# A change to a kernel

A Trainium2 kernel in raw Bass. Each change is traced through the code before it is run; then its result is given, and at the end why.

## The inputs

From the reference program:

~~~python
kernel_name = 'mk_adaln_ffn_d1_seqx_r2_032373'
_drawn_inputs = setup_inputs
def setup_inputs(seed: int=0):
    np.random.seed(seed)
    _w = jnp.asarray
    def _rec_inputs():
        import jax
        import jax.numpy as jnp
        _rk = jax.random.key(seed)
        x = -0.000125 + 0.9999 * jax.random.normal(jax.random.fold_in(_rk, 1), (2, 2048, 512), jnp.float32)
        _lenS = 2048 - jax.random.randint(jax.random.fold_in(_rk, 7), (2,), 0, max(1, 2048 // 4) + 1, jnp.int32)
        _lenS2 = 2048 - jax.random.randint(jax.random.fold_in(_rk, 8), (2,), 0, max(1, 2048 // 4) + 1, jnp.int32)
        cond_1024 = jax.random.uniform(jax.random.fold_in(_rk, 11), (2, 512), jnp.float32, 0.0, 0.999927)
        return (x, cond_1024)
    x, cond_1024 = _rec_inputs()
    def _L0_cond_setup():
        import jax, jax.numpy as jnp
        import numpy as np
        DT = 0.001
        key = jax.random.key(seed)
        k1, k2 = jax.random.split(key)
        inputs = jax.random.normal(k1, (16, 1024, 512), dtype=jnp.float32)
        initial_state = jax.random.uniform(k2, (16, 512), dtype=jnp.float32)
        return {'inputs': inputs, 'initial_state': initial_state}
    _L0_cond_all = _L0_cond_setup()
    _L0_cond_in = {k: v for k, v in _L0_cond_all.items() if k in ()}
    del _L0_cond_all
    def _L0_ffn_setup():
        import jax, jax.numpy as jnp
        import numpy as np
        B, S, D = (4, 1024, 512)
        N_EXPERTS, EXPERT_SIZE = (16, 128)
        WIDTH = N_EXPERTS * EXPERT_SIZE
        key = jax.random.key(seed)
        k_x, k_w1, k_w2, k_g = jax.random.split(key, 4)
        x = jax.random.normal(k_x, (B, S, D), dtype=jnp.float32)
        w1 = jax.random.normal(k_w1, (D, WIDTH), dtype=jnp.float32) / np.sqrt(D).astype(np.float32)
        b1 = jnp.zeros((WIDTH,), dtype=jnp.float32)
        w2 = jax.random.normal(k_w2, (WIDTH, D), dtype=jnp.float32) / np.sqrt(WIDTH).astype(np.float32)
        b2 = jnp.zeros((D,), dtype=jnp.float32)
        return {'x': x, 'w1': w1, 'b1': b1, 'w2': w2, 'b2': b2}
    _L0_ffn_all = _L0_ffn_setup()
    _L0_ffn_in = {k: v for k, v in _L0_ffn_all.items() if k in ('w1', 'b1', 'w2', 'b2')}
    del _L0_ffn_all
    return {'x': x, 'cond_1024': cond_1024, 'L0_ffn_w1': _L0_ffn_in['w1'], 'L0_ffn_b1': _L0_ffn_in['b1'], 'L0_ffn_w2': _L0_ffn_in['w2'], 'L0_ffn_b2': _L0_ffn_in['b2']}
def setup_inputs(seed=0):
    import zlib
    import numpy as np
    out = dict(_drawn_inputs(seed))
    spreads = {'L0_ffn_b1': (0.0, 0.8), 'L0_ffn_b2': (0.0, 0.8)}
    factors = {}
    for name, (base, spread) in spreads.items():
        noise = np.random.default_rng([zlib.crc32(name.encode()), seed]).standard_normal(out[name].shape)
        drawn = base * np.exp(spread * noise) if base else spread * noise
        out[name] = jnp.asarray(drawn.astype(out[name].dtype))
    for name, factor in factors.items():
        out[name] = (out[name] * factor).astype(out[name].dtype)
    return out
~~~

## The kernel

This version passes the check below. Parts that the changes do not touch are left out, as marked.

~~~python
from contextlib import ExitStack
import numpy as np
import concourse.bass as bass
from concourse import mybir
ALU = mybir.AluOpType
ACT = mybir.ActivationFunctionType
AXIS = mybir.AxisListType
F32 = mybir.dt.float32
BF16 = mybir.dt.bfloat16
I32 = mybir.dt.int32
P = 128
DT = 0.001
PER_DT = float(np.float32(1.0 / float(np.float32(DT))))
def spike_ffn(nc, x, x_turned, cond, cond_cols, w1, w_pairs, b1_cols, b2, out):
    B, S, D = x.shape
    F = w1.shape[1]
    BLK = S // P
    DC = D // P
    FC = F // P
    NE = B * DC
    ROWS = B * S
    XQ = 4
    TQ = BLK // XQ
    XH = 8
    TH = BLK // XH
    WQ = 4
    STRIP = 32
    STRIPS = P // STRIP
    BY_HAND = 9
    WARM = 8
    FAR = 4.0 * ROWS
    NOT_FIRST = 1024.0
    assert BLK == 16 and D == 512 and B == 2 and F == 2048
    x_blk = x.rearrange("b (p t) d -> b p t d", t=BLK)
    out_blk = out.rearrange("b (p t) d -> b p t d", t=BLK)
    out_rows = out.rearrange("b s d -> (b s) d")
    x_rows = x.rearrange("b s d -> (b s) d")
    x_sixteen = x_turned.rearrange("b d (k t) -> (b d k) t", t=BLK)
    def piece(q):
        return slice(q * TQ, (q + 1) * TQ)
    with ExitStack() as ctx:
        def sb(name, shape, dt=F32):
            return ctx.enter_context(nc.sbuf_tensor(name, shape, dt))
        def sem(name):
            return ctx.enter_context(nc.semaphore(name))
        def psum(name):
            return ctx.enter_context(nc.psum_tensor(name, [P, 512], F32))
# ... lines 48 to 51 left out
        total = [sb(f"total{b}", [P, D]) for b in range(B)]
        block_sum = sb("block_sum", [P, B, DC, P + 1])
        under = [sb(f"under{b}", [P, DC, P]) for b in range(B)]
        idle_part = sb("idle_part", [P, D])
        idle_base = sb("idle_base", [P, D])
        idle_row = sb("idle_row", [P, D])
        b2_row = sb("b2_row", [P, D])
        weigh = sb("weigh", [P, 7 * P], BF16)
        same = sb("same", [P, D], BF16)
        hot = sb("hot", [P, NE, P])
        spk_t = sb("spk_t", [P, DC, P])
        ident = sb("ident", [P, P])
        upper = sb("upper", [P, P])
        up_to = sb("up_to", [P, P])
        ones = sb("ones", [P, P])
        token_keep = sb("token_keep", [P, DC * BLK], BF16)
        b1_col = sb("b1_col", [P, FC])
        relu_b1 = sb("relu_b1", [P, FC])
        minus_relu_b1 = sb("minus_relu_b1", [P, FC])
# ... lines 71 to 98 left out
        token = sb("token", [P, NE])
        met = sb("met", [P, NE])
        is_first = sb("is_first", [P, NE])
        leads = sb("leads", [P, NE])
# ... lines 103 to 143 left out
        ps_met = psum("ps_met")
# ... lines 145 to 147 left out
        ps_spread = [ps_met, ps_turn]
# ... lines 149 to 159 left out
        const_ready = sem("const_ready")
        ones_ready = sem("ones_ready")
        pool_step = sem("pool_step")
        dve_step = sem("dve_step")
# ... lines 164 to 174 left out
        sums_ready = sem("sums_ready")
        idle_part_cleared = sem("idle_part_cleared")
        b2_first_in = sem("b2_first_in")
        idle_part_ready = sem("idle_part_ready")
        sixteen_listed = sem("sixteen_listed")
        sixteen_got = [sem(f"sixteen_got{b}") for b in range(B)]
        token_ready = sem("token_ready")
        token_spread = sem("token_spread")
        met_counted = sem("met_counted")
        leads_ready = sem("leads_ready")
        leads_before = sem("leads_before")
        slot_ready = sem("slot_ready")
        hot_ready = sem("hot_ready")
        slots_found = sem("slots_found")
        singles_listed = sem("singles_listed")
        general_listed = sem("general_listed")
        general_got = sem("general_got")
        odd_ready = sem("odd_ready")
        checks_summed = sem("checks_summed")
        redo_ready = sem("redo_ready")
        strip_first_ready = sem("strip_first_ready")
        strips_summed = sem("strips_summed")
        strips_copied = sem("strips_copied")
        idle_summed = sem("idle_summed")
# ... lines 199 to 223 left out
        def over(ap, n):
            return ap.rearrange("p (t o) -> p t o", o=1).to_broadcast([P, ap.shape[1], n])
        def along(ap, m):
            return ap.rearrange("p (o k) -> p o k", o=1).to_broadcast([P, m, ap.shape[1]])
        def own(b):
            return slice(b * DC, (b + 1) * DC)
        def redo_count(eng):
            return eng.value_load(redo_i[0:1, 0:1], min_val=1, max_val=BLK + 1)
        block = ctx.enter_context(nc.Block())
        @block.sync
        def _(sp):
            def load_pair(m):
                sp.dma_start(w_sb[:, m, :, :], w_pairs[m * P:(m + 1) * P, :, :]).then_inc(w_in[m], 16)
            def load_x(h):
                b, half = h // XH, h % XH
                tokens = slice(half * TH, (half + 1) * TH)
                sp.dma_start(x_sb[b][:, tokens, :], x_blk[b, :, tokens, :]).then_inc(x_in[b][half], 16)
# ... lines 241 to 260 left out
            for m in range(11, FC):
                load_pair(m)
            sp.dma_start(b2_row[:, :], b2.rearrange("(o d) -> o d", o=1).to_broadcast([P, D])).then_inc(b2_in, 16)
            for i in range(WQ):
                part = slice(i * (F // WQ), (i + 1) * (F // WQ))
                sp.dma_start(w1_sb[:, :, part], w1.rearrange("(c p) f -> p c f", p=P)[:, :, part]).then_inc(w1_in[i], 16)
            def store_idle(b, q):
                sp.wait_ge(idle_added[b][q], 1)
                sp.dma_start(out_blk[b, :, piece(q), :], x_sb[b][:, piece(q), :]).then_inc(idle_stored[b], 16)
# ... lines 270 to 276 left out
        def _(pool):
            steps = [0]
            def chain(ins):
                steps[0] += 1
                ins.then_inc(pool_step, 1)
                pool.wait_ge(pool_step, steps[0])
            chain(pool.memset(ones[:, :], 1.0))
            pool.sem_inc(ones_ready, 1)
            chain(pool.memset(ident[:, :], 0.0))
            chain(pool.memset(weigh[:, :], NOT_FIRST))
            pool.iota(part_i[:, :], pattern=[[1, 1]], base=0, channel_multiplier=1).then_inc(const_ready, 1)
            pool.iota(slot_i[:, :], pattern=[[1, P]], base=1, channel_multiplier=0).then_inc(const_ready, 1)
            pool.iota(sixteen_i[:, :], pattern=[[P * P, NE]], base=0, channel_multiplier=P).then_inc(const_ready, 1)
            pool.affine_select(out=up_to[:, :], in_=ones[:, :], compare_op=ALU.is_ge, fill=0.0, base=0,
                               pattern=[[1, P]], channel_multiplier=-1).then_inc(const_ready, 1)
            pool.wait_ge(first_columns_ready, 1)
            pool.affine_select(out=ident[:, :], in_=ident[:, :], compare_op=ALU.not_equal, fill=1.0, base=0,
                               pattern=[[-1, P]], channel_multiplier=1).then_inc(const_ready, 1)
            pool.affine_select(out=upper[:, :], in_=ones[:, :], compare_op=ALU.is_gt, fill=0.0, base=0,
                               pattern=[[1, P]], channel_multiplier=-1).then_inc(const_ready, 1)
            pool.affine_select(out=weigh[:, :], in_=weigh[:, :], compare_op=ALU.is_gt, fill=1.0, base=3 * P,
                               pattern=[[-1, 7 * P]], channel_multiplier=1).then_inc(const_ready, 1)
            last_row = pool.to_reg(ROWS - 1)
            for b in range(B):
                pool.wait_ge(sixteen_listed, b + 1)
                for c in range(DC):
                    col = b * DC + c
                    pool.indirect_dma_start(out=rates[:, col, :], out_offset=None, in_=x_sixteen,
                                            in_offset=bass.IndirectOffsetOnAxis(ap=sixteen_at[:, col:col + 1], axis=0)
                                            ).then_inc(sixteen_got[b], 16)
            def add_row(to, row):
                pool.indirect_dma_start(out=out_rows, out_offset=bass.IndirectOffsetOnAxis(ap=to, axis=0),
                                        in_=row, in_offset=None, bounds_check=last_row, oob_is_err=False,
                                        compute_op=ALU.add).then_inc(singles_scattered, 16)
            def add_idle(b, begin, end):
                for t in range(begin, end):
                    last = pool.tensor_tensor(x_sb[b][:, t, :], x_sb[b][:, t, :], idle_row[:, :], ALU.add)
                    if t % TQ == TQ - 1:
                        last.then_inc(idle_added[b][t // TQ], 1)
            pool.wait_ge(idle_copied, 1)
            pool.wait_ge(reading_psum, 1)
# ... lines 318 to 341 left out
            with pool.If(redo > 1):
                pool.wait_ge(singles_scattered, 16 * NE)
                pool.wait_ge(general_scattered, 16)
                pool.dma_start(own_init, cond.rearrange("(o b) d -> o b d", o=1).to_broadcast([P, B, D])).then_inc(
                    again_init_in, 16)
                for b in range(B):
                    with pool.Fori(1, redo) as tile:
# ... lines 349 to 355 left out
                        pool.indirect_dma_start(out=out_rows,
                                                out_offset=bass.IndirectOffsetOnAxis(ap=own_at_i[:, :], axis=0),
                                                in_=own_row, in_offset=None, bounds_check=last_row,
                                                oob_is_err=False).then_inc(again_scattered, 16)
                        pool.wait_ge(again_scattered, tile * 16 + b * BLK * 16)
                        pool.sem_inc(passed, 1)
# ... lines 362 to 364 left out
        def _(act):
            steps = [0]
            def chain(ins):
                steps[0] += 1
                ins.then_inc(act_step, 1)
                act.wait_ge(act_step, steps[0])
            act.dma_start(b1_col[:, :], b1_cols).then_inc(b1_in, 16)
            def table_chunk(m, part):
                act.wait_ge(w_in[m], 16)
                weights = table_hidden[:, m, part]
                chain(act.activation(weights, weights, ACT.Relu, bias=b1_col[:, m:m + 1], scale=PER_DT))
                act.activation(weights, weights, ACT.Identity, bias=minus_relu_b1[:, m:m + 1]).then_inc(table_hidden_ready, 1)
            def copy_sums(b):
                act.wait_ge(blocks_compared, b + 1)
                act.activation(block_sum[:, b, :, 1:P + 1], ps_turn[:, :].rearrange("p (c k) -> p c k", c=DC),
                               ACT.Copy).then_inc(sums_ready, 1)
            act.wait_ge(idle_part_cleared, 1)
            act.dma_start(idle_part[0:1, :], b2.rearrange("(o d) -> o d", o=1)).then_inc(b2_first_in, 16)
            act.wait_ge(b1_in, 16)
            act.activation(relu_b1[:, :], b1_col[:, :], ACT.Relu).then_inc(relu_b1_ready, 1)
            act.wait_ge(b1_ready, 1)
            for c in range(1, DC):
                table_chunk(0, slice(c * P, (c + 1) * P))
            for half in range(2):
                table_chunk(1, slice(half * 2 * P, (half + 1) * 2 * P))
            for m in range(2, FC):
                table_chunk(m, slice(0, D))
                if m == 6:
                    copy_sums(0)
                if m == 11:
                    copy_sums(1)
            act.wait_ge(strips_summed, 1)
            act.activation(idle_base[:, :], ps_idle[:, :], ACT.Copy).then_inc(strips_copied, 1)
            act.wait_ge(idle_summed, 1)
            act.activation(idle_row[:, :], ps_idle[:, :], ACT.Copy).then_inc(idle_copied, 1)
            def relu_hidden(m, summed, count, ready):
                act.wait_ge(summed, count)
                act.activation(hidden[m], ps_hidden[m % 2][:, 0:P], ACT.Relu,
                               bias=b1_col[:, m:m + 1], scale=PER_DT).then_inc(ready, 1)
            for m in range(FC):
                relu_hidden(m, hidden_summed, m + 1, hidden_ready)
                if 1 <= m <= DC:
                    act.activation(table_row[m - 1], ps_table[m - 1][:, :], ACT.Copy).then_inc(table_rows_ready, 1)
            act.wait_ge(redo_ready, 1)
            redo = redo_count(act)
            with act.If(redo > 1):
                for b in range(B):
                    with act.Fori(1, redo) as tile:
                        act.wait_ge(again_spk_turned, tile + b * BLK)
                        act.activation(spk_t[:, :, :], ps_small[:, :].rearrange("p (c k) -> p c k", c=DC),
                                       ACT.Copy).then_inc(again_spk_copied, 1)
# ... lines 416 to 422 left out
        def _(dve):
            steps = [0]
            def chain(ins):
                steps[0] += 1
                ins.then_inc(dve_step, 1)
                dve.wait_ge(dve_step, steps[0])
# ... lines 429 to 435 left out
            def first_columns():
                dve.wait_ge(b1_in, 16)
                dve.tensor_scalar(minus_relu_b1[:, :], b1_col[:, :], -1.0, 0.0, ALU.mult, ALU.min).then_inc(b1_ready, 1)
                dve.wait_ge(w_in[0], 16)
                weights = table_hidden[:, 0, 0:P]
                chain(dve.tensor_scalar(weights, weights, PER_DT, b1_col[:, 0:1], ALU.mult, ALU.add))
                dve.wait_ge(b1_ready, 1)
                dve.tensor_scalar(weights, weights, 0.0, minus_relu_b1[:, 0:1], ALU.max, ALU.add).then_inc(
                    first_columns_ready, 1)
            def idle_by_hand(m):
                if m == 0:
                    dve.wait_ge(relu_b1_ready, 1)
                    dve.wait_ge(b2_first_in, 16)
                dve.wait_ge(w_in[m] if m > 0 else w2_first_in, 16)
                step = dve.scalar_tensor_tensor(out=idle_part[:, :], in0=w2_sb[:, m, :], scalar=relu_b1[:, m:m + 1],
                                                in1=idle_part[:, :], op0=ALU.mult, op1=ALU.add)
                if m < BY_HAND - 1:
                    chain(step)
                else:
                    step.then_inc(idle_part_ready, 1)
            def rise_levels():
                dve.wait_ge(start_in, 16)
                chain(dve.tensor_copy(start_t[:, :, :], along(start_c[:, :], 2)))
                chain(dve.tensor_tensor(below[:, :, :], start_t[:, :, :], goal[:, :, :], ALU.subtract))
                chain(dve.tensor_tensor(below[:, :, :], below[:, :, :], half_ulp[:, :, :], ALU.add))
                dve.tensor_scalar(theta_p[:, :, :], below[:, :, :], -(1.0 - 2.0 ** -24), None, ALU.mult)
                chain(dve.tensor_scalar(theta_q[:, :, :], below[:, :, :], -1.0, None, ALU.mult))
                chain(dve.scalar_tensor_tensor(out=theta[:, :, :], in0=theta_q[:, :, :], scalar=2.0 ** -24 * (1 + 2.0 ** -10),
                                               in1=theta_q[:, :, :], op0=ALU.mult, op1=ALU.add))
                for guess in (theta_q, theta_p):
                    chain(dve.tensor_tensor(theta_c[:, :, :], guess[:, :, :], start_t[:, :, :], ALU.add))
                    chain(dve.tensor_tensor(theta_c[:, :, :], theta_c[:, :, :], goal[:, :, :], ALU.is_ge))
                    chain(dve.copy_predicated(theta[:, :, :], theta_c[:, :, :].bitcast(I32), guess[:, :, :]))
                chain(dve.tensor_scalar(theta_sum[:, :, :], theta[:, :, :], PER_DT, None, ALU.mult))
                chain(dve.tensor_scalar(some[:, :], theta[:, 0, :], 0.0, None, ALU.is_gt))
            def names():
                dve.wait_ge(const_ready, 3)
                chain(dve.tensor_copy(slot_name[:, :], slot_i[:, :]))
                chain(dve.tensor_copy(sixteen_f[:, :], sixteen_i[:, :]))
                chain(dve.tensor_scalar(strip_i[:, :], part_i[:, :], STRIP - 1, None, ALU.bitwise_and))
                dve.tensor_scalar(strip_first[:, :], strip_i[:, :], 0.0, None, ALU.is_equal).then_inc(strip_first_ready, 1)
            def block_totals(b, begin, end):
                for h in range(begin, end):
                    dve.wait_ge(x_in[b][h], 16)
                    tokens = x_sb[b][:, h * TH:(h + 1) * TH, :]
                    if h == 0:
                        chain(dve.tensor_scalar(total_two[b][:, :, :], tokens, 0.0, None, ALU.max))
                    else:
                        chain(dve.scalar_tensor_tensor(out=total_two[b][:, :, :], in0=tokens, scalar=0.0,
                                                       in1=total_two[b][:, :, :], op0=ALU.max, op1=ALU.add))
                if end == XH:
                    dve.tensor_tensor(total[b][:, :], total_two[b][:, 0, :], total_two[b][:, 1, :], ALU.add).then_inc(
                        totals_ready, 1)
            def find_blocks(b):
                mine = own(b)
                dve.wait_ge(totals_summed, b + 1)
                chain(dve.tensor_tensor(under[b][:, :, :], ps_turn[:, :].rearrange("p (c k) -> p c k", c=DC),
                                        over(theta_sum[:, 0, mine], P), ALU.is_lt))
                dve.sem_inc(blocks_compared, 1)
                chain(dve.tensor_reduce(blocks_under[:, mine], under[b][:, :, :], AXIS.X, ALU.add))
                dve.scalar_tensor_tensor(out=sixteen_at[:, mine], in0=blocks_under[:, mine], scalar=float(P - 1),
                                         in1=sixteen_f[:, mine], op0=ALU.min, op1=ALU.add).then_inc(sixteen_listed, 1)
            def find_bases(b):
                mine = own(b)
                dve.wait_ge(sums_ready, b + 1)
                chain(dve.scalar_tensor_tensor(out=valid[:, mine], in0=blocks_under[:, mine], scalar=P - 0.5,
                                               in1=some[:, mine], op0=ALU.is_lt, op1=ALU.mult))
                chain(dve.scalar_tensor_tensor(out=under[b][:, :, :], in0=under[b][:, :, :], scalar=DT,
                                               in1=block_sum[:, b, :, 1:P + 1], op0=ALU.mult, op1=ALU.mult))
                dve.tensor_scalar(far[:, mine], valid[:, mine], -FAR, FAR + 1.0 + b * S, ALU.mult, ALU.add)
                chain(dve.tensor_reduce(sum_at[:, mine], under[b][:, :, :], AXIS.X, ALU.max))
                chain(dve.scalar_tensor_tensor(out=token_base[:, mine], in0=blocks_under[:, mine], scalar=float(BLK),
                                               in1=far[:, mine], op0=ALU.mult, op1=ALU.add))
            def find_tokens(b):
                mine = own(b)
                flat = rates[:, mine, :].rearrange("p e t -> p (e t)")
                dve.wait_ge(sixteen_got[b], 16 * DC)
                chain(dve.tensor_scalar(flat, flat, 0.0, DT, ALU.max, ALU.mult))
                chain(dve.tensor_tensor_scan(climb[:, mine, :].rearrange("p e t -> p (e t)"), token_keep[:, :], flat, 0.0,
                                             ALU.mult, ALU.add))
                chain(dve.tensor_tensor(climb[:, mine, :], climb[:, mine, :], over(sum_at[:, mine], BLK), ALU.add))
                chain(dve.tensor_tensor(under_16[:, mine, :], climb[:, mine, :], over(theta[:, 0, mine], BLK), ALU.is_lt))
                chain(dve.tensor_reduce(tokens_under[:, mine], under_16[:, mine, :], AXIS.X, ALU.add))
                chain(dve.scalar_tensor_tensor(out=token[:, mine], in0=tokens_under[:, mine], scalar=BLK - 1.0,
                                               in1=token_base[:, mine], op0=ALU.min, op1=ALU.add))
                dve.sem_inc(token_ready, 1)
            def count_met(b):
                dve.wait_ge(token_spread, b + 1)
                dve.wait_ge(const_ready, 7)
                if b == B - 1:
                    dve.sem_inc(reading_psum, 1)
                for c in range(DC):
                    col = b * DC + c
                    chain(dve.scalar_tensor_tensor(out=same[:, :], in0=ps_spread[b][:, :], scalar=token[:, col:col + 1],
                                                   in1=weigh[:, (3 - c) * P:(7 - c) * P], op0=ALU.is_equal, op1=ALU.mult,
                                                   accum_out=met[:, col:col + 1]))
                dve.sem_inc(met_counted, 1)
            def find_leads(b):
                mine = own(b)
                chain(dve.scalar_tensor_tensor(out=is_first[:, mine], in0=met[:, mine], scalar=NOT_FIRST - 0.5,
                                               in1=valid[:, mine], op0=ALU.is_lt, op1=ALU.mult))
                chain(dve.scalar_tensor_tensor(out=leads[:, mine], in0=met[:, mine], scalar=1.5,
                                               in1=is_first[:, mine], op0=ALU.is_gt, op1=ALU.mult))
                chain(dve.tensor_tensor_scan(leads_run[:, mine], ones[:, 0:DC], leads[:, mine], 0.0, ALU.mult, ALU.add))
                dve.sem_inc(leads_ready, 1)
            def find_slots(b):
                mine = own(b)
                dve.wait_ge(leads_before, b + 1)
                chain(dve.scalar_tensor_tensor(out=slot[:, mine], in0=leads_run[:, mine], scalar=ps_small[:, b:b + 1],
                                               in1=leads[:, mine], op0=ALU.add, op1=ALU.mult))
                chain(dve.tensor_tensor(hot[:, mine, :], over(slot[:, mine], P), along(slot_name[:, :], DC), ALU.is_equal))
                dve.sem_inc(hot_ready, 1)
            def list_singles():
                chain(dve.tensor_tensor(single[:, :], is_first[:, :], leads[:, :], ALU.subtract))
                chain(dve.tensor_scalar(not_single[:, :], single[:, :], -FAR, FAR - 1.0, ALU.mult, ALU.add))
                dve.tensor_tensor(to_single[:, :], token[:, :], not_single[:, :], ALU.add).then_inc(singles_listed, 1)
            def first_spikes():
                dve.wait_ge(slots_found, 1)
                chain(dve.tensor_tensor(spk_t[:, :, :], over(token[:, own(0)], P), along(ps_slots[:, 0:P], DC), ALU.is_equal))
            def second_spikes():
                dve.wait_ge(slots_found, 2)
                for c in range(DC):
                    last = dve.scalar_tensor_tensor(out=spk_t[:, c, :], in0=ps_slots[:, P:2 * P],
                                                    scalar=token[:, DC + c:DC + c + 1], in1=spk_t[:, c, :],
                                                    op0=ALU.is_equal, op1=ALU.add)
                    if c < DC - 1:
                        last.then_inc(dve_step, 1)
                steps[0] += DC - 1
                last.then_inc(spk_ready, 1)
            def find_odd():
                dve.tensor_tensor(over_two[:, :].rearrange("p (b c) -> p b c", b=B), block_sum[:, :, :, P],
                                  theta_sum[:, 1, :].rearrange("p (b c) -> p b c", b=B), ALU.is_ge)
                chain(dve.tensor_scalar(under_zero[:, :], start_c[:, :], 0.0, None, ALU.is_lt))
                chain(dve.tensor_tensor(over_two[:, :], over_two[:, :], under_zero[:, :], ALU.add))
                chain(dve.tensor_reduce(checks[:, 1:2], over_two[:, :], AXIS.X, ALU.add))
            def count_crowd():
                chain(dve.tensor_tensor(checks[:, 0:1], leads_run[:, DC - 1:DC], leads_run[:, NE - 1:NE], ALU.add))
                dve.sem_inc(odd_ready, 1)
            def list_general():
                for b in range(B):
                    chain(dve.scalar_tensor_tensor(out=diagonal[:, :], in0=ps_slots[:, b * P:(b + 1) * P], scalar=1.0,
                                                   in1=ident[:, :], op0=ALU.mult, op1=ALU.mult, accum_out=slot_rows[:, b:b + 1]))
                chain(dve.tensor_tensor(slot_row[:, :], slot_rows[:, 0:1], slot_rows[:, 1:2], ALU.add))
                chain(dve.tensor_scalar(none_far[:, :], slot_row[:, :], 0.5, FAR, ALU.is_lt, ALU.mult))
                dve.tensor_scalar(from_general[:, :], slot_row[:, :], -1.0, 0.0, ALU.add, ALU.max)
                dve.scalar_tensor_tensor(out=to_general[:, :], in0=slot_row[:, :], scalar=-1.0, in1=none_far[:, :],
                                         op0=ALU.add, op1=ALU.add).then_inc(general_listed, 1)
            def judge():
                dve.wait_ge(checks_summed, 1)
                chain(dve.tensor_scalar(crowd[:, :], ps_checks[:, 0:1], P + 0.5, None, ALU.is_gt))
                chain(dve.tensor_tensor(redo_f[:, :], ps_checks[:, 1:2], crowd[:, :], ALU.add))
                chain(dve.tensor_scalar(redo_f[:, :], redo_f[:, :], 0.5, float(BLK), ALU.is_gt, ALU.mult))
                dve.tensor_scalar(redo_i[:, :], redo_f[:, :], 1.0, None, ALU.add).then_inc(redo_ready, 1)
            def add_idle(b, begin, end):
                dve.wait_ge(idle_copied, 1)
                tokens = x_sb[b][:, begin:end, :]
                last = dve.tensor_tensor(tokens, tokens, along(ps_idle[:, :], end - begin), ALU.add)
                if end % TQ == 0:
                    last.then_inc(idle_added[b][end // TQ - 1], 1)
            first_columns()
            idle_by_hand(0)
# ... lines 597 to 603 left out
            block_totals(0, 4, 6)
            idle_by_hand(4)
            block_totals(0, 6, XH)
            idle_by_hand(5)
            block_totals(1, 0, 1)
            find_blocks(0)
            idle_by_hand(6)
            block_totals(1, 1, 3)
            idle_by_hand(7)
            block_totals(1, 3, 5)
            find_bases(0)
            block_totals(1, 5, 6)
            idle_by_hand(8)
            block_totals(1, 6, XH)
            find_blocks(1)
            find_tokens(0)
            find_bases(1)
            count_met(0)
            find_leads(0)
            dve.wait_ge(idle_copied, 1)
            dve.sem_inc(reading_psum, 1)
            add_idle(0, 0, 4)
            find_tokens(1)
            find_slots(0)
            count_met(1)
            find_leads(1)
            first_spikes()
            find_slots(1)
            dve.sem_inc(reading_psum, 1)
            add_idle(0, 4, 8)
            second_spikes()
            add_idle(0, 8, 12)
            add_idle(1, 0, 4)
            add_idle(1, 4, 8)
            list_singles()
            list_general()
            find_odd()
            count_crowd()
            judge()
            dve.wait_ge(general_got, 16)
            dve.wait_ge(b2_in, 16)
# ... lines 645 to 647 left out
            def loop_chain(ins):
                ins.then_inc(loop_step, 1)
                dve.wait_ge(loop_step, 1)
                dve.sem_clear(loop_step)
            def round_down(to, sums):
                loop_chain(dve.tensor_copy(own_near, sums))
                loop_chain(dve.tensor_tensor(to, own_near, sums, ALU.is_gt))
                loop_chain(dve.tensor_tensor(to, own_near, to, ALU.subtract))
# ... lines 656 to 704 left out
        def _(pe):
            def parts_ready(m, end):
                if m == 0:
                    return end - 1
                return DC - 1 + (end + 1) // 2 if m == 1 else DC + m
            def table_part(m, begin, end):
                if m == 0 and end == 1:
                    pe.wait_ge(first_columns_ready, 1)
                else:
                    pe.wait_ge(table_hidden_ready, parts_ready(m, end))
                if m == 0:
                    pe.wait_ge(w2_first_in, 16)
                for c in range(begin, end):
                    last = pe.matmul(ps_table[c][:, :], table_hidden[:, m, c * P:(c + 1) * P], w2_sb[:, m, :],
                                     start=(m == 0), stop=(m == FC - 1))
                if end == DC:
                    last.then_inc(table_summed, 1)
            def table_chunk(m):
                table_part(m, 0, DC)
            def add_strips(begin, end):
                pe.wait_ge(relu_b1_ready, 1)
                for k in range(begin, end):
                    m = BY_HAND + k
                    strip = slice(k % STRIPS * STRIP, (k % STRIPS + 1) * STRIP)
                    if m < FC:
                        pe.wait_ge(w_in[m], 16)
                        pe.matmul(ps_idle[strip, :], relu_b1[:, m:m + 1].to_broadcast([P, STRIP]), w2_sb[:, m, :],
                                  start=(k < STRIPS), stop=(m > FC - STRIPS))
                    else:
                        pe.wait_ge(idle_part_ready, 1)
                        pe.matmul(ps_idle[strip, :], ones[:, 0:STRIP], idle_part[:, :],
                                  start=False, stop=True).then_inc(strips_summed, 1)
            def join_strips():
                pe.wait_ge(strips_copied, 1)
                pe.wait_ge(strip_first_ready, 1)
                pe.matmul(ps_idle[:, :], strip_first[:, 0:1].to_broadcast([P, P]), idle_base[:, :],
                          start=True, stop=True).then_inc(idle_summed, 1)
            def sum_totals(b):
                pe.wait_ge(totals_ready, b + 1)
                if b > 0:
                    pe.wait_ge(sums_ready, b)
                else:
                    pe.wait_ge(const_ready, 4)
                for c in range(DC):
                    last = pe.matmul(ps_turn[:, c * P:(c + 1) * P], total[b][:, c * P:(c + 1) * P], up_to[:, :],
                                     start=True, stop=True)
                last.then_inc(totals_summed, 1)
            def spread_tokens(b):
                pe.wait_ge(token_ready, b + 1)
                if b == 0:
                    pe.wait_ge(const_ready, 5)
                else:
                    pe.wait_ge(sums_ready, B)
                for c in range(DC):
                    col = b * DC + c
                    last = pe.transpose(ps_spread[b][:, c * P:(c + 1) * P], token[:, col:col + 1].to_broadcast([P, P]), ident[:, :])
                last.then_inc(token_spread, 1)
            def count_leads(b):
                pe.wait_ge(leads_ready, b + 1)
                pe.wait_ge(const_ready, 6)
                last = pe.matmul(ps_small[:, b:b + 1], upper[:, :], leads_run[:, (b + 1) * DC - 1:(b + 1) * DC],
                                 start=True, stop=(b == 0))
                if b > 0:
                    last = pe.matmul(ps_small[:, b:b + 1], ones[:, :], leads_run[:, DC - 1:DC], start=False, stop=True)
                last.then_inc(leads_before, 1)
            def sum_checks():
                pe.wait_ge(odd_ready, 1)
                pe.wait_ge(table_rows_ready, DC)
                pe.matmul(ps_checks[:, 0:2], ones[:, :], checks[:, :], start=True, stop=True).then_inc(checks_summed, 1)
            def find_slots(b):
                pe.wait_ge(hot_ready, b + 1)
                if b == 0:
                    pe.wait_ge(met_counted, 1)
                for c in range(DC):
                    col = b * DC + c
                    last = pe.matmul(ps_slots[:, b * P:(b + 1) * P], token[:, col:col + 1].to_broadcast([P, P]),
                                     hot[:, col, :], start=(c == 0), stop=(c == DC - 1))
                last.then_inc(slots_found, 1)
            def first_layer(ready, base):
                for m in range(FC):
                    if m >= 2:
                        pe.wait_ge(ready, base + m - 1)
                    for c in range(DC):
                        last = pe.matmul(ps_hidden[m % 2][:, 0:P], w1_sb[:, c, m * P:(m + 1) * P],
                                         spk_t[:, c, :], start=(c == 0), stop=(c == DC - 1))
                    yield last
            def second_layer(ready, base):
                for m in range(FC):
                    pe.wait_ge(ready, base + m + 1)
                    last = pe.matmul(ps_out[:, :], hidden[m], w2_sb[:, m, :], start=(m == 0), stop=(m == FC - 1))
                return last
# ... lines 796 to 798 left out
            for c in range(DC):
                table_part(0, c, c + 1)
            table_part(1, 0, 2)
            table_part(1, 2, DC)
            for m in range(2, 6):
                table_chunk(m)
            sum_totals(0)
            for m in range(6, 9):
                table_chunk(m)
            table_chunk(9)
            table_part(10, 0, 3)
            sum_totals(1)
            table_part(10, 3, DC)
            table_chunk(11)
            spread_tokens(0)
            add_strips(0, FC - BY_HAND + 1)
            table_part(12, 0, 1)
            join_strips()
            table_part(12, 1, 3)
            count_leads(0)
            table_part(12, 3, DC)
            table_part(13, 0, 3)
            spread_tokens(1)
            table_part(13, 3, DC)
            find_slots(0)
            table_part(14, 0, 3)
            count_leads(1)
            table_part(14, 3, DC)
            table_part(15, 0, 1)
            find_slots(1)
            table_part(15, 1, DC)
            pe.wait_ge(spk_ready, 1)
            for i in range(WQ):
                pe.wait_ge(w1_in[i], 16)
            for last in first_layer(hidden_ready, 0):
                last.then_inc(hidden_summed, 1)
            sum_checks()
            second_layer(hidden_ready, 0).then_inc(out_summed, 1)
            pe.wait_ge(redo_ready, 1)
            redo = redo_count(pe)
            with pe.If(redo > 1):
                pe.wait_ge(row_ready, 1)
                for b in range(B):
                    for c in range(DC):
                        pe.transpose(ps_turn[:, c * P:(c + 1) * P], block_sum[:, b, c, 0:P], ident[:, :])
                    for c in range(DC):
                        last = pe.transpose(ps_met[:, c * P:(c + 1) * P], block_sum[:, b, c, 1:P + 1], ident[:, :])
                    last.then_inc(again_turned, 1)
                    with pe.Fori(1, redo) as tile:
                        pe.wait_ge(again_spk_ready, tile + b * BLK)
                        for c in range(DC):
                            last = pe.transpose(ps_small[:, c * P:(c + 1) * P], own_spk[:, c * P:(c + 1) * P], ident[:, :])
                        last.then_inc(again_spk_turned, 1)
                        pe.wait_ge(again_spk_copied, tile + b * BLK)
                        base = tile * FC + (b * BLK * FC - FC)
                        for last in first_layer(again_hidden_ready, base):
                            last.then_inc(again_hidden_summed, 1)
                        second_layer(again_hidden_ready, base).then_inc(again_out_summed, 1)
                    pe.sem_inc(passed, 1)
                pe.sem_inc(passed, 1)
            pe.sem_inc(passed, 1)
def kernel(**inputs):
# ... lines 861 to 865 left out
    B, S, D = x.shape
# ... lines 867 to 877 left out
    for name, value in layouts.items():
        a = np.ascontiguousarray(value)
        arrays[f"in_{name}"] = a
        args.append(nc.dram_tensor(f"in_{name}", a.shape, mybir.dt.from_np(a.dtype), kind="ExternalInput").ap())
    out = nc.dram_tensor("out", (B, S, D), mybir.dt.float32, kind="ExternalOutput").ap()
# ... lines 883 to 886 left out
~~~

## The check

Each version is built for the chip and then run in the instruction-level simulator with its race detector on. The run must end, and the outputs must be finite and agree with the reference within bounds. A version can fail by a data race, a semaphore race, a deadlock, NaN or inf, wrong values, a read of memory that it has not written, or a refusal by the build. The simulator fills memory that was never written with NaN and refuses most reads of bytes that still belong to an earlier tile.

## Change 1, to the kernel above

~~~diff
--- before.py
+++ after.py
@@ -26,7 +26,7 @@
     WQ = 4
     STRIP = 32
     STRIPS = P // STRIP
-    BY_HAND = 9
+    BY_HAND = 13
     WARM = 8
     FAR = 4.0 * ROWS
     NOT_FIRST = 1024.0
@@ -58,6 +58,14 @@
         b2_row = sb("b2_row", [P, D])
         weigh = sb("weigh", [P, 7 * P], BF16)
         same = sb("same", [P, D], BF16)
+        signs = sb("signs", [P, D], BF16)
+        order_i = sb("order_i", [P, DC], I32)
+        order = sb("order", [P, DC])
+        mark = sb("mark", [P, DC])
+        minus_levels = sb("minus_levels", [P, 3, DC])
+        sign_sums = sb("sign_sums", [P, 3, DC])
+        behind = sb("behind", [P, DC])
+        alike = sb("alike", [P, DC])
         hot = sb("hot", [P, NE, P])
         spk_t = sb("spk_t", [P, DC, P])
         ident = sb("ident", [P, P])
@@ -181,6 +189,8 @@
         token_ready = sem("token_ready")
         token_spread = sem("token_spread")
         met_counted = sem("met_counted")
+        levels_ready = sem("levels_ready")
+        signs_summed = sem("signs_summed")
         leads_ready = sem("leads_ready")
         leads_before = sem("leads_before")
         slot_ready = sem("slot_ready")
@@ -286,6 +296,7 @@
             chain(pool.memset(weigh[:, :], NOT_FIRST))
             pool.iota(part_i[:, :], pattern=[[1, 1]], base=0, channel_multiplier=1).then_inc(const_ready, 1)
             pool.iota(slot_i[:, :], pattern=[[1, P]], base=1, channel_multiplier=0).then_inc(const_ready, 1)
+            pool.iota(order_i[:, :], pattern=[[P, DC]], base=0, channel_multiplier=1).then_inc(const_ready, 1)
             pool.iota(sixteen_i[:, :], pattern=[[P * P, NE]], base=0, channel_multiplier=P).then_inc(const_ready, 1)
             pool.affine_select(out=up_to[:, :], in_=ones[:, :], compare_op=ALU.is_ge, fill=0.0, base=0,
                                pattern=[[1, P]], channel_multiplier=-1).then_inc(const_ready, 1)
@@ -393,10 +404,20 @@
                     copy_sums(0)
                 if m == 11:
                     copy_sums(1)
+            def sum_signs(c):
+                for k in range(3):
+                    chain(act.activation(signs[:, :], ps_met[:, :], ACT.Sign, bias=minus_levels[:, k, c:c + 1],
+                                         accum_out=sign_sums[:, k, c:c + 1]))
+                act.sem_inc(signs_summed, 1)
             act.wait_ge(strips_summed, 1)
             act.activation(idle_base[:, :], ps_idle[:, :], ACT.Copy).then_inc(strips_copied, 1)
+            act.wait_ge(token_spread, 1)
+            act.wait_ge(levels_ready, 1)
+            sum_signs(0)
             act.wait_ge(idle_summed, 1)
             act.activation(idle_row[:, :], ps_idle[:, :], ACT.Copy).then_inc(idle_copied, 1)
+            for c in range(1, DC):
+                sum_signs(c)
             def relu_hidden(m, summed, count, ready):
                 act.wait_ge(summed, count)
                 act.activation(hidden[m], ps_hidden[m % 2][:, 0:P], ACT.Relu,
@@ -469,9 +490,10 @@
                 chain(dve.tensor_scalar(theta_sum[:, :, :], theta[:, :, :], PER_DT, None, ALU.mult))
                 chain(dve.tensor_scalar(some[:, :], theta[:, 0, :], 0.0, None, ALU.is_gt))
             def names():
-                dve.wait_ge(const_ready, 3)
+                dve.wait_ge(const_ready, 4)
                 chain(dve.tensor_copy(slot_name[:, :], slot_i[:, :]))
                 chain(dve.tensor_copy(sixteen_f[:, :], sixteen_i[:, :]))
+                chain(dve.tensor_copy(order[:, :], order_i[:, :]))
                 chain(dve.tensor_scalar(strip_i[:, :], part_i[:, :], STRIP - 1, None, ALU.bitwise_and))
                 dve.tensor_scalar(strip_first[:, :], strip_i[:, :], 0.0, None, ALU.is_equal).then_inc(strip_first_ready, 1)
             def block_totals(b, begin, end):
@@ -518,10 +540,23 @@
                 chain(dve.tensor_reduce(tokens_under[:, mine], under_16[:, mine, :], AXIS.X, ALU.add))
                 chain(dve.scalar_tensor_tensor(out=token[:, mine], in0=tokens_under[:, mine], scalar=BLK - 1.0,
                                                in1=token_base[:, mine], op0=ALU.min, op1=ALU.add))
+                if b == 0:
+                    chain(dve.scalar_tensor_tensor(out=mark[:, :], in0=order[:, :], scalar=2.0 ** -10, in1=token[:, mine],
+                                                   op0=ALU.mult, op1=ALU.add))
                 dve.sem_inc(token_ready, 1)
+            def name_levels():
+                mine = own(0)
+                dve.tensor_scalar(minus_levels[:, 0, :], token[:, mine], -1.0, 0.25, ALU.mult, ALU.add)
+                dve.tensor_scalar(minus_levels[:, 1, :], token[:, mine], -1.0, -0.75, ALU.mult, ALU.add)
+                dve.tensor_scalar(minus_levels[:, 2, :], mark[:, :], -1.0, None, ALU.mult).then_inc(levels_ready, 1)
+            def compare_marks():
+                dve.wait_ge(signs_summed, DC)
+                dve.tensor_tensor(alike[:, :], sign_sums[:, 0, :], sign_sums[:, 1, :], ALU.subtract)
+                chain(dve.tensor_tensor(behind[:, :], sign_sums[:, 0, :], sign_sums[:, 2, :], ALU.subtract))
+                dve.sem_inc(met_counted, 1)
             def count_met(b):
                 dve.wait_ge(token_spread, b + 1)
-                dve.wait_ge(const_ready, 7)
+                dve.wait_ge(const_ready, 8)
                 if b == B - 1:
                     dve.sem_inc(reading_psum, 1)
                 for c in range(DC):
@@ -529,18 +564,19 @@
                     chain(dve.scalar_tensor_tensor(out=same[:, :], in0=ps_spread[b][:, :], scalar=token[:, col:col + 1],
                                                    in1=weigh[:, (3 - c) * P:(7 - c) * P], op0=ALU.is_equal, op1=ALU.mult,
                                                    accum_out=met[:, col:col + 1]))
-                dve.sem_inc(met_counted, 1)
             def find_leads(b):
                 mine = own(b)
-                chain(dve.scalar_tensor_tensor(out=is_first[:, mine], in0=met[:, mine], scalar=NOT_FIRST - 0.5,
+                chain(dve.scalar_tensor_tensor(out=is_first[:, mine], in0=behind[:, :] if b == 0 else met[:, mine],
+                                               scalar=2.0 if b == 0 else NOT_FIRST - 0.5,
                                                in1=valid[:, mine], op0=ALU.is_lt, op1=ALU.mult))
-                chain(dve.scalar_tensor_tensor(out=leads[:, mine], in0=met[:, mine], scalar=1.5,
+                chain(dve.scalar_tensor_tensor(out=leads[:, mine], in0=alike[:, :] if b == 0 else met[:, mine],
+                                               scalar=3.0 if b == 0 else 1.5,
                                                in1=is_first[:, mine], op0=ALU.is_gt, op1=ALU.mult))
                 chain(dve.tensor_tensor_scan(leads_run[:, mine], ones[:, 0:DC], leads[:, mine], 0.0, ALU.mult, ALU.add))
                 dve.sem_inc(leads_ready, 1)
             def find_slots(b):
                 mine = own(b)
-                dve.wait_ge(leads_before, b + 1)
+                dve.wait_ge(leads_before, B)
                 chain(dve.scalar_tensor_tensor(out=slot[:, mine], in0=leads_run[:, mine], scalar=ps_small[:, b:b + 1],
                                                in1=leads[:, mine], op0=ALU.add, op1=ALU.mult))
                 chain(dve.tensor_tensor(hot[:, mine, :], over(slot[:, mine], P), along(slot_name[:, :], DC), ALU.is_equal))
@@ -550,7 +586,7 @@
                 chain(dve.tensor_scalar(not_single[:, :], single[:, :], -FAR, FAR - 1.0, ALU.mult, ALU.add))
                 dve.tensor_tensor(to_single[:, :], token[:, :], not_single[:, :], ALU.add).then_inc(singles_listed, 1)
             def first_spikes():
-                dve.wait_ge(slots_found, 1)
+                dve.wait_ge(slots_found, B)
                 chain(dve.tensor_tensor(spk_t[:, :, :], over(token[:, own(0)], P), along(ps_slots[:, 0:P], DC), ALU.is_equal))
             def second_spikes():
                 dve.wait_ge(slots_found, 2)
@@ -615,23 +651,29 @@
             block_totals(1, 5, 6)
             idle_by_hand(8)
             block_totals(1, 6, XH)
+            idle_by_hand(9)
+            idle_by_hand(10)
             find_blocks(1)
             find_tokens(0)
+            name_levels()
+            idle_by_hand(11)
+            idle_by_hand(12)
             find_bases(1)
-            count_met(0)
-            find_leads(0)
             dve.wait_ge(idle_copied, 1)
             dve.sem_inc(reading_psum, 1)
             add_idle(0, 0, 4)
             find_tokens(1)
+            count_met(1)
+            compare_marks()
+            find_leads(0)
+            find_leads(1)
             find_slots(0)
-            count_met(1)
-            find_leads(1)
-            first_spikes()
             find_slots(1)
             dve.sem_inc(reading_psum, 1)
-            add_idle(0, 4, 8)
+            add_idle(0, 4, 6)
+            first_spikes()
             second_spikes()
+            add_idle(0, 6, 8)
             add_idle(0, 8, 12)
             add_idle(1, 0, 4)
             add_idle(1, 4, 8)
@@ -733,7 +775,7 @@
                     else:
                         pe.wait_ge(idle_part_ready, 1)
                         pe.matmul(ps_idle[strip, :], ones[:, 0:STRIP], idle_part[:, :],
-                                  start=False, stop=True).then_inc(strips_summed, 1)
+                                  start=(k < STRIPS), stop=True).then_inc(strips_summed, 1)
             def join_strips():
                 pe.wait_ge(strips_copied, 1)
                 pe.wait_ge(strip_first_ready, 1)
@@ -744,7 +786,7 @@
                 if b > 0:
                     pe.wait_ge(sums_ready, b)
                 else:
-                    pe.wait_ge(const_ready, 4)
+                    pe.wait_ge(const_ready, 5)
                 for c in range(DC):
                     last = pe.matmul(ps_turn[:, c * P:(c + 1) * P], total[b][:, c * P:(c + 1) * P], up_to[:, :],
                                      start=True, stop=True)
@@ -752,16 +794,17 @@
             def spread_tokens(b):
                 pe.wait_ge(token_ready, b + 1)
                 if b == 0:
-                    pe.wait_ge(const_ready, 5)
+                    pe.wait_ge(const_ready, 6)
                 else:
                     pe.wait_ge(sums_ready, B)
                 for c in range(DC):
                     col = b * DC + c
-                    last = pe.transpose(ps_spread[b][:, c * P:(c + 1) * P], token[:, col:col + 1].to_broadcast([P, P]), ident[:, :])
+                    last = pe.transpose(ps_spread[b][:, c * P:(c + 1) * P],
+                                        (mark[:, c:c + 1] if b == 0 else token[:, col:col + 1]).to_broadcast([P, P]), ident[:, :])
                 last.then_inc(token_spread, 1)
             def count_leads(b):
                 pe.wait_ge(leads_ready, b + 1)
-                pe.wait_ge(const_ready, 6)
+                pe.wait_ge(const_ready, 7)
                 last = pe.matmul(ps_small[:, b:b + 1], upper[:, :], leads_run[:, (b + 1) * DC - 1:(b + 1) * DC],
                                  start=True, stop=(b == 0))
                 if b > 0:
@@ -811,22 +854,21 @@
             table_part(10, 3, DC)
             table_chunk(11)
             spread_tokens(0)
+            table_part(12, 0, 1)
             add_strips(0, FC - BY_HAND + 1)
-            table_part(12, 0, 1)
+            table_part(12, 1, 2)
             join_strips()
-            table_part(12, 1, 3)
+            table_part(12, 2, DC)
+            table_chunk(13)
+            spread_tokens(1)
+            table_chunk(14)
+            table_part(15, 0, 1)
             count_leads(0)
-            table_part(12, 3, DC)
-            table_part(13, 0, 3)
-            spread_tokens(1)
-            table_part(13, 3, DC)
+            count_leads(1)
+            table_part(15, 1, 2)
             find_slots(0)
-            table_part(14, 0, 3)
-            count_leads(1)
-            table_part(14, 3, DC)
-            table_part(15, 0, 1)
             find_slots(1)
-            table_part(15, 1, DC)
+            table_part(15, 2, DC)
             pe.wait_ge(spk_ready, 1)
             for i in range(WQ):
                 pe.wait_ge(w1_in[i], 16)
~~~

### Trace

1. Hunks in order.
- `BY_HAND` 9 to 13: `idle_by_hand`, `add_strips`, `ps_idle`.
- New SBUF: `signs`, `order_i`, `order`, `mark`, `minus_levels`, `sign_sums`, `behind`, `alike`.
- New semaphores `levels_ready`, `signs_summed`.
- Pool: `iota(order_i)`, one more `const_ready` increment.
- ACT: `sum_signs` reads `ps_met`, writes `signs`, `sign_sums`.
- `names`: wait 4, copy of `order`.
- `find_tokens` writes `mark`; new `name_levels`, `compare_marks`; `met_counted` moves.
- `find_leads(0)` reads `behind`, `alike`; `find_slots` and `first_spikes` wait for B.
- DVE order: four more `idle_by_hand`, `count_met(0)` removed, tail reordered.
- PE: `start=(k < STRIPS)`, const waits raised by one, `mark` transposed, order changed.

2. `const_ready`. Increments are now 1 part_i, 2 slot_i, 3 order_i, 4 sixteen_i, 5 up_to, 6 ident, 7 upper, 8 weigh. The waits are names 4, sum_totals 5, spread_tokens 6, count_leads 7, count_met 8. Each still lands on the constant it needs, and `order_i` sits inside the 4.

3. Strips. `add_strips(0, 4)` runs k=0..3, m=13..16, on partitions 0-31, 32-63, 64-95, 96-127. All have start true; for m=13..15 `stop=(m > 12)` is true. At k=3, m=16=FC, so the `idle_part` branch writes strip 3 with start true. All 128 partitions are written before `strips_summed`. `idle_by_hand(12)` fails `m < 12` and increments `idle_part_ready` once. Calls 0 and 4..12 are printed; lines 597 to 603 are left out, and 1..3 are not visible there. Chunks 0..12 by hand and 13..15 on PE cover FC=16.

4. Can the new waits close a cycle? PE `add_strips` needs `idle_by_hand(12)`. Before it DVE needs `totals_summed` 2 (PE `sum_totals(1)`, earlier) and `sixteen_got[0]` (Pool, after `find_blocks(0)`). ACT table chunks 12..15 follow `copy_sums(1)`, which needs `find_blocks(1)`, earlier on DVE. ACT `sum_signs(0)` needs `token_spread` 1 (before `add_strips`) and `levels_ready` (before `idle_by_hand(11)`). `join_strips` needs only `strips_copied`. `compare_marks` needs `signs_summed` 4; ACT's columns 1..3 follow `idle_summed` with no further wait. `count_leads(0)` and `(1)` need `leads_ready` 1, 2, both raised before DVE waits on `leads_before` 2. Both `hot_ready` increments precede the wait for `slots_found` 2. No cycle appears among the printed lines.

5. Values. `mark = token + i/1024`, i = c·128+p ≤ 511, so the offset is below 0.5. The largest b=0 token is about FAR+1+128·16+15 = 18448, under 2^15, where the fp32 step is 2^-9. Marks of invalid entries can tie, but `valid` masks them in `is_first`, and `leads` multiplies by `is_first`. Valid tokens are at most 2048 and are exact.
With n equal tokens, sign(mark_j − t + 0.25) − sign(mark_j − t − 0.75) is 2 for an equal token and 0 otherwise, so `alike` = 2n, and `> 3` means n ≥ 2. `behind` adds 2 per earlier equal entry, 0 per later one, and for itself 1 − sign(0). That gives 1 when sign(0)=0, and `< 2` means first. The Trainium skill ("ScalarE: Activation LUTs") lists sign among the functions and says ±0 takes a per-function constant; it does not give the value. A bias pointer and an fp32 accumulator output are legal ACT operands.

6. Who writes the new names before they are read? `order` is written in `names`, chained; its call lies in the lines left out. `mark` is chained before `sem_inc(token_ready)`, which PE waits on. `token` is chained before `name_levels`.

7. `minus_levels`. Three DVE writes go to disjoint slices, and only the last carries `then_inc(levels_ready, 1)`. ACT reads all three after that wait. The Trainium skill ("PSUM — Partial Sum Buffer") states that the VectorE queue is strict FIFO and that an engine-attached increment fires on completion. The three writes share one in-order datapath and none reads another's output. This is taken as ordered, with some residual doubt about the detector.

8. `sum_signs`. Each activation is chained, so the repeated writes of `signs` are ordered, with `act_step` counting on through twelve more steps. `signs_summed` rises after the third chain wait, reaching 1, 2, 3, 4; DVE waits for 4, which only the last increment gives. The `idle_row` copy between reads `ps_idle`, a different tensor.

9. `compare_marks`. `alike` is written without a chain, then `behind` is chained. `alike` is first read by the second instruction of `find_leads(0)`, two chain waits later. The wait on the later `behind` instruction, in the same FIFO, plus the intervening op, closes this read-after-write.

10. `ps_met` bank. PE writes it in `spread_tokens(0)`; ACT reads after `token_spread` 1. DVE no longer reads it as `ps_spread[0]`. The next likely writer is `find_slots` on `ps_slots`, which may alias it (lines 145 to 147 are left out). PE waits `met_counted` 1, now raised once in `compare_marks` after `signs_summed` 4 and after `count_met(1)`. All ACT reads precede it. The redo transposes follow `redo_ready`.

11. `ps_small`. `count_leads(0)` and `(1)` both run before DVE reads, since `find_slots` waits for `leads_before` 2. The second start clears bits over column 0, whose group has ended, and data stays. If `ps_small` aliases `ps_turn` or `ps_met`, `leads_ready` 1 now follows `count_met(1)` and `compare_marks`, so those reads are done. If it aliases `ps_idle`, the old code already had `add_idle` reads later, which would be destroyed, so that alias is excluded by values.

12. `ps_slots`. Both writes finish before `first_spikes` through `slots_found` 2. If it aliased `ps_small`, `find_slots(0)` on PE could collide with DVE `find_slots(1)` reading `ps_small[:, 1:2]`, as PE waits only `hot_ready` 1. The `met_counted` wait points to `ps_met` instead; the defining line is left out.

13. `ps_idle`. ACT reads for `idle_base`, PE rewrites after `strips_copied`, ACT copies to `idle_row`, and DVE reads after `idle_copied`. ACT then reads only `ps_met` while DVE reads `ps_idle`, `ps_turn`: different tensors of one bank each. `spread_tokens(1)` keeps its `sums_ready` 2 wait.

14. `add_idle(0, 4, 6)` has 6 % 4 ≠ 0 and no increment; `add_idle(0, 6, 8)` increments `idle_added[0][1]`, and FIFO completion covers tokens 4..5. `reading_psum` still takes three increments; its waits at lines 318 to 341 are left out, and Pool's wait for 1 is met only by the first. `token_spread`: DVE now waits only for 2, ACT for 1, and the second increment follows `token_ready` 2, which is not ordered after ACT's wait through `idle_copied`... corrected: ACT's wait precedes `idle_copied`, which DVE awaits before `find_tokens(1)`, so it is ordered.

15. Space. Growth is about 1 KiB for `signs` plus small tiles; the total cannot be formed from the printed lines.

16. Weighing. No fault is certain. The riskiest new access is ACT reading `ps_met` ahead of PE's `find_slots` writes, closed by `dve.wait_ge(signs_summed, DC)` before `met_counted`. Remaining risks are SBUF space, sign(0), and the unchained `minus_levels` and `alike` writes. The forecast is a pass.

Verdict before the run: it passes the check (chance of passing: 66 in 100).

### Result

The version passed the check. It also gave the right result on a Trainium2 chip.

## Why change 1 passed

A near version failed with a data race:

~~~text
PsumBankConflict: PSUM bank conflict (core 0): DVE READ(ps_met) and the earlier PE WRITE(ps_met) both use PSUM bank 1, partitions 0-31, and nothing orders them: the earlier instruction is PE instruction #102 and engine DVE is only synchronized with PE instructions through #98.
Prior Instruction I-1314 :  PE Matmult out=[dt.float32@ps_met_set+128:[[512, 128], [1, 128]]] in=[dt.float32@hot_set+896:[[1024, 128], [1, 128]], dt.float32@token_set+7:[[8, 128], [0, 128]]] start_tensor_calc=False stop_tensor_calc=True tile_size=(128, 128) tile_position=(0, 0)  update:S[slots_found]++1
[cut]
~~~

From that version to this one:

~~~diff
--- before.py
+++ after.py
@@ -587,5 +587,5 @@
                 dve.tensor_tensor(to_single[:, :], token[:, :], not_single[:, :], ALU.add).then_inc(singles_listed, 1)
             def first_spikes():
-                dve.wait_ge(slots_found, 1)
+                dve.wait_ge(slots_found, B)
                 chain(dve.tensor_tensor(spk_t[:, :, :], over(token[:, own(0)], P), along(ps_slots[:, 0:P], DC), ALU.is_equal))
             def second_spikes():
@@ -670,8 +670,9 @@
             find_slots(0)
             find_slots(1)
+            dve.sem_inc(reading_psum, 1)
+            add_idle(0, 4, 6)
             first_spikes()
-            dve.sem_inc(reading_psum, 1)
             second_spikes()
-            add_idle(0, 4, 8)
+            add_idle(0, 6, 8)
             add_idle(0, 8, 12)
             add_idle(1, 0, 4)
~~~

The weakest place was the bank that `ps_slots` occupies. The message shows a PE matmul with a `hot` operand and `update:S[slots_found]++1` writing `ps_met` at +128, so `ps_slots` lies in `ps_met`'s bank. Offsets `hot_set+896` (7·128) and `token_set+7` give col 7: b=1, c=3, the last matmul of PE `find_slots(1)`.

The change made PE issue `find_slots(0)` and `find_slots(1)` back to back, and put DVE `find_slots(1)`, which raises `hot_ready` to 2, ahead of `first_spikes()`. With `dve.wait_ge(slots_found, 1)`, DVE was ordered only after #98, four matmuls before #102. The DVE read, `ps_slots[:, 0:P]` in `first_spikes`, the only printed DVE read of `ps_slots` that is not behind a wait for 2, could then overlap writes to columns 128 to 255.

The rule comes from the Trainium skill ("PSUM — Partial Sum Buffer") and the message agrees: two engines on one bank and quadrant collide even at disjoint columns. On the chip that is an error status and wrong reads; the near version on a chip is not run.

`dve.wait_ge(slots_found, B)` closes it: the value 2 arrives only on completion of the last matmul. In the kernel before the change the wait for 1 was safe because `first_spikes()` ran before DVE `find_slots(1)`, and PE's second group waited for `hot_ready` 2.

The trace in hindsight. The forecast was right. Step 12 decided it: "Both writes finish before `first_spikes` through `slots_found` 2". Step 16 ranked ACT's `ps_met` reads as riskiest, while the near version broke at `first_spikes`.

Step 4 has one false sentence: "`join_strips` needs only `strips_copied`" leaves out `pe.wait_ge(strip_first_ready, 1)`. That wait is unchanged and is met by `names`, so the finding of no cycle stands. Step 14's "not ordered" was corrected in place.

Steps 3, 6, 10, 11, 12 and 14 rested partly on left-out lines, step 15 on an unformed total. The message confirms the guess of steps 10 and 12 that `ps_slots` shares `ps_met`'s bank. The pass settles SBUF space and the detector's acceptance of the unchained `minus_levels` and `alike` writes. The right result on the chip shows sign(0) suits `behind < 2` for the inputs run.

To carry over. When a reordering lets a second matmul group write other columns of a PSUM tile before the first group's columns are read, check that the reader's semaphore count covers the last matmul into that bank, not only the group it reads.
